# A change to a kernel

A Trainium2 kernel in raw Bass. Each change is traced through the code before it is run; then its result is given, and at the end why.

## The inputs

From the reference program:

~~~python
kernel_name = 'mk_macaron_d1_jaxref_r8_f1ea65'
~~~

The reference program's inputs, by name, type and shape:

~~~text
L0_attn_x: float32 [16, 512, 128]
L0_attn_w_q: float32 [128, 1024]
L0_attn_w_k: float32 [128, 1024]
L0_attn_w_v: float32 [128, 1024]
L0_attn_w_proj: float32 [1024, 128]
L0_attn_b_proj: float32 [128]
L0_attn_ln_gamma: float32 [128]
L0_attn_ln_beta: float32 [128]
L0_ffn_w_gate: float32 [352, 128]
L0_ffn_w_up: float32 [352, 128]
L0_ffn_w_down: float32 [128, 352]
~~~

## The kernel

This version passes the check below. Parts that the changes do not touch are left out, as marked.

~~~python
from contextlib import ExitStack
import concourse.bass as bass
from concourse import mybir
F32 = mybir.dt.float32
F32R = mybir.dt.float32r
I32 = mybir.dt.int32
ALU = mybir.AluOpType
ACT = mybir.ActivationFunctionType
AX = mybir.AxisListType
B, S, D = 16, 512, 128
NH, HD = 16, 64
PAIRS = NH // 2
NP = B * PAIRS
FF = 352
T = S // 128
BLK = 16
XB = D // BLK
HB = FF // BLK
FP = 384
FT = FP // 128
EXP_BITS = 0x40800000
ALPHA = 0.75 * 2.0 ** 22
BETA = 1.5 * 2.0 ** 22
# ... lines 24 to 28 left out
    def sb(self, name, shape, dt=F32):
        return self.ctx.enter_context(self.nc.sbuf_tensor(name, shape, dt))
    def ps(self, name, shape):
        return self.ctx.enter_context(self.nc.psum_tensor(name, shape, F32))
    def sem(self, name):
        return self.ctx.enter_context(self.nc.semaphore(name))
# ... lines 35 to 38 left out
class QuantSems:
    def __init__(self, mem, name):
# ... lines 41 to 44 left out
        self.exps = mem.sem(f"{name}_exps")
        self.magic = mem.sem(f"{name}_magic")
        self.added = mem.sem(f"{name}_added")
        self.grid = mem.sem(f"{name}_grid")
        self.quant = mem.sem(f"{name}_quant")
def make_program(nc, x_in, w_q, w_k, w_v, w_proj, b_proj, gamma_in, beta_in, w_gate, w_up, w_down, out):
    v, a, g, pe_ = nc.vector, nc.scalar, nc.gpsimd, nc.tensor
    x_g = x_in.rearrange("b (t p) d -> b p t d", p=128)
    out_g = out.rearrange("b (t p) d -> b p t d", p=128)
    with ExitStack() as whole:
        mem = Mem(nc, whole)
        ident = mem.sb("ident", [128, 128])
        neg_half = mem.sb("neg_half", [128, T])
        gamma = mem.sb("gamma", [128, D])
        beta = mem.sb("beta", [128, D])
# ... lines 60 to 67 stand in the diff
        s_const = mem.sem("s_const")
        s_wraw = mem.sem("s_wraw")
        def ffn_block(last):
            tag = "L" if last else "F"
            EPS2 = 1e-6 if last else 1e-5
            with ExitStack() as scope:
                m = Mem(nc, scope)
                two = range(2)
                xin = [m.sb(f"{tag}xin{i}", [128, T * D]) for i in two]
                xn = [m.sb(f"{tag}xn{i}", [128, T * D]) for i in two]
# ... lines 78 to 83 left out
                scale = [m.sb(f"{tag}scale{i}", [128, T * HB]) for i in two]
# ... lines 85 to 93 left out
                xout = [m.sb(f"{tag}xout{i}", [128, T * D]) for i in two]
# ... lines 95 to 191 left out
                def apply_norm(eng, srs, c, dst, src, i):
                    eng.wait_ge(srs, c + 1)
                    for t in range(T):
                        ins = v.tensor_scalar(dst[:, t * D:(t + 1) * D], src[:, t * D:(t + 1) * D],
                                              mean[i][:, t:t + 1], rstd[i][:, t:t + 1], ALU.subtract, ALU.mult)
                    return ins
                with nc.Block() as block:
                    @block.sync
                    def _(sp):
                        if not last:
                            wraw = h[1][:, 0:NW].rearrange("p (k f) -> p k f", k=3)
                            sp.wait_ge(s_pad, 1)
                            for k, w in enumerate((w_gate, w_up)):
                                sp.dma_start(wraw[:, k, 0:256].rearrange("p (t d) -> p t d", t=2),
                                             w[0:256, :].rearrange("(t p) d -> p t d", p=128)).then_inc(s_wraw, 16)
                                sp.dma_start(wraw[0:FF - 256, k, 256:384], w[256:FF, :]).then_inc(s_wraw, 16)
                            sp.dma_start(wraw[:, 2, 0:FF], w_down).then_inc(s_wraw, 16)
                            for i in two:
                                sp.dma_start(xin[i][:, :].rearrange("p (t d) -> p t d", t=T), x_g[i]).then_inc(s_x[i], 16)
# ... lines 211 to 231 stand in the diff
                            n = NW // BLK
                            src = h[1][:, 0:NW]
                            dve.wait_ge(s_wraw, 80)
                            quant_vector_a(dve, hs, n, 0, src, 1)
                            quant_vector_b(dve, hs, n, 0, 1)
                            quant_vector_c(dve, hs, n, 0, 1)
                            quant_vector_d(dve, hs, n, 0, 1)
# ... lines 239 to 245 stand in the diff
                                    norm_vector(dve, Y[:, bass.ds(2 * j + i, 1), :].rearrange("p o n -> p (o n)"), s_st2, s_mv2, 0, i)
                                for part in (aggr_vector, aggr_vector2, aggr_vector3, aggr_vector4):
                                    for i in two:
                                        part(dve, s_st2, s_mv2, s_ve2, 2 * j + i, EPS2, i)
                                for i in two:
                                    apply_norm(dve, s_rstd2, 2 * j + i, xn[i],
                                               Y[:, bass.ds(2 * j + i, 1), :].rearrange("p o n -> p (o n)"), i).then_inc(s_ln2, 1)
                                for i in two:
                                    dve.wait_ge(s_ln2, 2 * j + i + 1)
                                    v.tensor_tensor(xn[i][:, :].rearrange("p (t d) -> p t d", t=T),
                                                    xn[i][:, :].rearrange("p (t d) -> p t d", t=T),
                                                    gamma[:, :].rearrange("p (o d) -> p o d", o=1).broadcast_to([128, T, D]),
                                                    ALU.mult).then_inc(s_sc, 1)
                                for i in two:
                                    dve.wait_ge(s_sc, 6 * j + i + 1)
                                    v.tensor_tensor(xn[i][:, :].rearrange("p (t d) -> p t d", t=T),
                                                    xn[i][:, :].rearrange("p (t d) -> p t d", t=T),
                                                    beta[:, :].rearrange("p (o d) -> p o d", o=1).broadcast_to([128, T, D]),
# ... lines 264 to 272 stand in the diff
                                else:
                                    dve.wait_ge(s_x[i], 16 * (j + 1))
                                norm_vector(dve, xin[i], s_st, s_mv, 2 * j + i, i)
# ... lines 276 to 278 left out
                            for i in two:
                                if not last and not first:
                                    dve.wait_ge(s_hT_ps, 2 * j + i - 1)
                                    dve.wait_ge(s_y, 2 * j + i - 1)
                                apply_norm(dve, s_rstd, 2 * j + i, xn[i], xin[i], i).then_inc(s_xn, 1)
# ... lines 284 to 297 left out
                            for i in two:
                                for t in range(T):
                                    dve.wait_ge(s_silu, 8 * j + 4 * i + t + 1)
                                    v.tensor_tensor(h[i][:, t * FF:(t + 1) * FF], sg[i][:, t % 2, :],
                                                    pGU[:, t % 2, 1, 0:FF], ALU.mult).then_inc(s_h, 1)
# ... lines 303 to 313 left out
                            for i in two:
                                quant_vector_e(dve, hs, n, c + i, i)
                            for i in two:
# ... lines 317 to 323 stand in the diff
                            if not last:
# ... lines 325 to 331 stand in the diff
                                for i in two:
                                    apply_norm(dve, s_rstd2, 2 * j + i, xn[i], xout[i], i).then_inc(s_ln2, 1)
                        body(0, True)
                        with dve.Fori(1, B // 2) as j:
                            body(j, False)
                    @block.gpsimd
                    def _(pool):
                        if not last:
                            g.memset(h[1][:, :], 0.0).then_inc(s_pad, 1)
                            g.memset(ident[:, :], 0.0).then_inc(s_ident, 1)
                            g.memset(neg_half[:, :], -0.5).then_inc(s_ident, 1)
                            pool.wait_ge(s_ident, 2)
                            g.affine_select(out=ident[:, :], in_=ident[:, :], compare_op=ALU.not_equal, fill=1.0,
                                            base=0, pattern=[[-1, 128]], channel_multiplier=1).then_inc(s_ident, 1)
                        if not last:
# ... lines 347 to 353 stand in the diff
                        with pool.Fori(0, B // 2) as j:
                            if last:
                                for i in two:
# ... lines 357 to 411 left out
                    def _(pe):
# ... lines 413 to 424 left out
                        def body(j, first):
                            for i in two:
                                pe.wait_ge(xs.quant, 2 * j + i + 1)
                                if not first and not last:
                                    pe.wait_ge(s_hT, 2 * j + i - 1)
                                for t in range(T):
                                    ins = tr(pT[i][:, t * 128:(t + 1) * 128], hqT[i][:, 0, t * 128:(t + 1) * 128])
                                ins.then_inc(s_xqT_ps, 1)
                            for i in two:
                                pe.wait_ge(s_xqT, 2 * j + i + 1)
                                for t in range(T):
                                    if not (first and i == 0 and t < 2):
                                        pe.wait_ge(s_h, 8 * j + 4 * i + t - 1)
                                    for k in range(2):
                                        ins = pe_.matmul(pGU[:, t % 2, k, 0:FF], xqT[i][:, t * 128:(t + 1) * 128],
                                                         wguT[:, k, 0:FF], start=True, stop=True)
                                    ins.then_inc(s_gu, 1)
                            for i in two:
                                pe.wait_ge(hs.quant, 2 * j + W0 + i + 1)
                                for t in range(T):
                                    if not (first and i == 0 and t < 2):
                                        pe.wait_ge(s_hqT, 8 * j + 4 * i + t - 1)
                                    for c in range(FT):
                                        ins = tr(pH[t % 2][:, c * 128:(c + 1) * 128], q[i][:, t, c * 128:(c + 1) * 128])
                                    ins.then_inc(s_hqT_ps, 1)
                            for i in two:
                                for t in range(T):
                                    pe.wait_ge(s_hqT, 8 * j + 4 * i + t + 1)
                                    for c in range(FT):
                                        ins = pe_.matmul(pT[i][:, t * 128:(t + 1) * 128], hqT[i][:, c, t * 128:(t + 1) * 128],
                                                         wdT[:, c, :], start=c == 0, stop=c == FT - 1)
                                ins.then_inc(s_down, 1)
                            if not last:
                                for i in two:
                                    pe.wait_ge(s_ln2, 2 * j + i + 1)
                                    pe.wait_ge(s_res, 2 * j + i + 1)
                                    for t in range(T):
                                        ins = tr(pT[i][:, t * 128:(t + 1) * 128], xn[i][:, t * 128:(t + 1) * 128])
                                    ins.then_inc(s_hT_ps, 1)
                        body(0, True)
# ... lines 465 to 479 stand in the diff
        if not isinstance(count, int) or count > 0:
            eng.wait_ge(sem, count)
    def steps(eng, body):
        for j in range(LOOP.start):
# ... lines 484 to 518 stand in the diff
        s_xc = m.sem("s_xc")
        s_q = m.sem("s_q")
        s_k = m.sem("s_k")
# ... lines 522 to 684 stand in the diff
                def split_product(out, w, x):
# ... lines 686 to 777 stand in the diff
def kernel(**inputs):
    import numpy as _np
# ... lines 780 to 792 left out
~~~

## The check

Each version is built for the chip and then run in the instruction-level simulator with its race detector on. The run must end, and the outputs must be finite and agree with the reference within bounds. A version can fail by a data race, a semaphore race, a deadlock, NaN or inf, wrong values, a read of memory that it has not written, or a refusal by the build. The simulator fills memory that was never written with NaN and refuses most reads of bytes that still belong to an earlier tile.

## Change 1, to the kernel above

~~~diff
--- before.py
+++ after.py
@@ -60,8 +60,7 @@
         bproj = mem.sb("bproj", [128, D])
         wguT = mem.sb("wguT", [128, 2, FP])
         wdT = mem.sb("wdT", [128, FT, D])
-        wproj = mem.sb("wproj", [128, PAIRS, D])
-        X1 = mem.sb("X1", [128, B, T * D])
+        x1 = nc.dram_tensor("x1", (B, 128, T * D), F32, kind="Internal").ap()
         Y = mem.sb("Y", [128, B, T * D])
         xhT = mem.sb("xhT", [128, B * S])
         s_ident = mem.sem("s_ident")
@@ -211,21 +210,32 @@
                             sp.dma_start(gamma[:, :], gamma_in.rearrange("(a d) -> a d", a=1).broadcast_to([128, D])).then_inc(s_const, 16)
                             sp.dma_start(beta[:, :], beta_in.rearrange("(a d) -> a d", a=1).broadcast_to([128, D])).then_inc(s_const, 16)
                             sp.dma_start(bproj[:, :], b_proj.rearrange("(a d) -> a d", a=1).broadcast_to([128, D])).then_inc(s_const, 16)
-                            sp.dma_start(wproj[:, :, :], w_proj.rearrange("(j p) d -> p j d", p=128)).then_inc(s_const, 16)
-                            with sp.Fori(0, B // 2 - 1) as j:
-                                for i in two:
-                                    sp.wait_ge(s_res, 2 * j + i + 1)
+                            sp.wait_ge(s_const, 48)
+                        else:
+                            for i in two:
+                                sp.dma_start(xin[i][:, :], x1[i]).then_inc(s_x[i], 16)
+                        def store(k, i):
+                            if last:
+                                sp.dma_start(out_g[bass.ds(k, 1)].rearrange("o p t d -> (o p) t d"),
+                                             xout[i][:, :].rearrange("p (t d) -> p t d", t=T)).then_inc(s_out[i], 16)
+                            else:
+                                sp.dma_start(x1[bass.ds(k, 1)].rearrange("o p n -> (o p) n"),
+                                             xout[i][:, :]).then_inc(s_out[i], 16)
+                        with sp.Fori(0, B // 2 - 1) as j:
+                            for i in two:
+                                sp.wait_ge(s_res, 2 * j + i + 1)
+                                if last:
+                                    sp.dma_start(xin[i][:, :], x1[bass.ds(2 * j + i + 2, 1)]
+                                                 .rearrange("o p n -> (o p) n")).then_inc(s_x[i], 16)
+                                else:
                                     sp.dma_start(xin[i][:, :].rearrange("p (t d) -> p t d", t=T),
                                                  x_g[bass.ds(2 * j + i + 2, 1)].rearrange("o p t d -> (o p) t d")).then_inc(s_x[i], 16)
-                            sp.wait_ge(s_const, 64)
-                        else:
-                            with sp.Fori(0, B // 2) as j:
-                                for i in two:
-                                    sp.wait_ge(s_res, 2 * j + i + 1)
-                                    sp.dma_start(out_g[bass.ds(2 * j + i, 1)].rearrange("o p t d -> (o p) t d"),
-                                                 xout[i][:, :].rearrange("p (t d) -> p t d", t=T)).then_inc(s_out[i], 16)
-                            for i in two:
-                                sp.wait_ge(s_out[i], 16 * (B // 2))
+                                store(2 * j + i, i)
+                        for i in two:
+                            sp.wait_ge(s_res, B - 1 + i)
+                            store(B - 2 + i, i)
+                        for i in two:
+                            sp.wait_ge(s_out[i], 16 * (B // 2))
                     @block.vector
                     def _(dve):
                         if not last:
@@ -239,7 +249,7 @@
                             quant_vector_e(dve, hs, n, 0, 1)
                             quant_vector_f(dve, hs, n, 0, 1)
                         else:
-                            dve.wait_ge(s_const, 64)
+                            dve.wait_ge(s_const, 48)
                         def body(j, first):
                             if last:
                                 for i in two:
@@ -264,9 +274,8 @@
                                                     ALU.add).then_inc(s_sc, 1)
                                 for i in two:
                                     dve.wait_ge(s_sc, 6 * j + i + 3)
-                                    v.tensor_tensor(xin[i][:, :], xn[i][:, :],
-                                                    X1[:, bass.ds(2 * j + i, 1), :].rearrange("p o n -> p (o n)"),
-                                                    ALU.add).then_inc(s_sc, 1)
+                                    dve.wait_ge(s_x[i], 16 * (j + 1))
+                                    v.tensor_tensor(xin[i][:, :], xn[i][:, :], xin[i][:, :], ALU.add).then_inc(s_sc, 1)
                             for i in two:
                                 if last:
                                     dve.wait_ge(s_sc, 6 * j + i + 5)
@@ -317,7 +326,7 @@
                                 quant_vector_f(dve, hs, n, c + i, i)
                             for i in two:
                                 dve.wait_ge(s_down, 2 * j + i + 1)
-                                if last and not first:
+                                if not first:
                                     dve.wait_ge(s_out[i], 16 * j)
                                 v.scalar_tensor_tensor(xout[i][:, :], pT[i][:, :], 0.5, xin[i][:, :],
                                                        ALU.mult, ALU.add).then_inc(s_res, 1)
@@ -325,7 +334,6 @@
                                 for i in two:
                                     dve.wait_ge(s_res, 2 * j + i + 1)
                                     norm_vector(dve, xout[i], s_st2, s_mv2, 0, i)
-                                    v.tensor_copy(X1[:, bass.ds(2 * j + i, 1), :].rearrange("p o n -> p (o n)"), xout[i][:, :])
                                 for part in (aggr_vector, aggr_vector2, aggr_vector3, aggr_vector4):
                                     for i in two:
                                         part(dve, s_st2, s_mv2, s_ve2, 2 * j + i, EPS2, i)
@@ -347,7 +355,7 @@
                             quant_pool_a(pool, hs, NW // BLK, 0, h[1][:, 0:NW], 1)
                             quant_pool_b(pool, hs, NW // BLK, 0,
                                          blocks(q[1][:, :, :].rearrange("p t f -> p (t f)")[:, 0:NW]), 1)
-                            pool.wait_ge(s_const, 64)
+                            pool.wait_ge(s_const, 48)
                             pool.wait_ge(s_wT_ps, 3)
                         for i in two:
                             g.memset(q[i][:, :, FF:FP], 0.0)
@@ -465,15 +473,17 @@
                         with pe.Fori(1, B // 2) as j:
                             body(j, False)
         ffn_block(False)
-        attention(nc, w_q, w_k, w_v, ident, wproj, xhT, Y)
+        attention(nc, w_q, w_k, w_v, w_proj, ident, xhT, Y)
         ffn_block(True)
-def attention(nc, w_q, w_k, w_v, ident, wproj, xhT, Y):
+def attention(nc, w_q, w_k, w_v, w_proj, ident, xhT, Y):
     v, a, g, pe_ = nc.vector, nc.scalar, nc.gpsimd, nc.tensor
-    UNITS = 4 * NP
-    QT = 2
+    NX = 2 * NP
     KT = S // 128
+    UNITS = KT * NX
     LOOP = range(2, NP // 2)
     SCALE = float(HD) ** -0.5
+    VC = HD + 1
+    PC = D + 1
     def there(n, count):
         return not isinstance(n, int) or 0 <= n < count
     def wait(eng, sem, count):
@@ -484,35 +494,43 @@
             body(j)
         with eng.Fori(LOOP.start, LOOP.stop) as j:
             body(j)
-        for j in range(LOOP.stop, LOOP.stop + 2):
-            body(j)
+        body(LOOP.stop)
+    def half(hd):
+        return slice(64 * hd, 64 * hd + 64)
     with ExitStack() as scope:
         m = Mem(nc, scope)
         W = m.sb("W", [128, PAIRS, 3, 2, 128], F32R)
         wst = [m.sb(f"wst{i}", [128, 3, 2, 128], F32R) for i in range(2)]
+        wpa = m.sb("wpa", [VC, NH, PC])
         ones = m.sb("ones", [128, 1])
         xf = [m.sb(f"xf{i}", [128, S]) for i in range(2)]
         xc = [m.sb(f"xc{i}", [128, 2, S], F32R) for i in range(2)]
         QA = [m.sb(f"QA{i}", [128, 2, S], F32R) for i in range(2)]
+        QB = [m.sb(f"QB{i}", [128, 2, S], F32R) for i in range(2)]
         KA = [m.sb(f"KA{i}", [128, 2, S], F32R) for i in range(2)]
         KB = [m.sb(f"KB{i}", [128, 2, S], F32R) for i in range(2)]
-        V = [m.sb(f"V{i}", [128, KT, 128]) for i in range(2)]
-        E = [m.sb(f"E{i}", [128, QT, S]) for i in range(2)]
-        ET = [m.sb(f"ET{i}", [128, QT, KT * 128]) for i in range(2)]
-        O = [m.sb(f"O{i}", [128, KT, 128]) for i in range(2)]
-        OT = [m.sb(f"OT{i}", [128, S]) for i in range(2)]
-        nmax = m.sb("nmax", [128, 8, QT])
-        total = m.sb("total", [128, 8, QT])
-        recip = m.sb("recip", [128, 8, QT])
-        pS = [m.ps(f"pS{i}", [128, QT, S]) for i in range(2)]
-        pT = [m.ps(f"pTr{i}", [128, KT * 128]) for i in range(2)]
+        VA = [m.sb(f"VA{i}", [128, KT, 2, VC], F32R) for i in range(2)]
+        VB = [m.sb(f"VB{i}", [128, KT, 2, VC], F32R) for i in range(2)]
+        E = [m.sb(f"E{i}", [128, S]) for i in range(4)]
+        EH = [m.sb(f"EH{i}", [128, S], F32R) for i in range(4)]
+        EL = [m.sb(f"EL{i}", [128, S], F32R) for i in range(4)]
+        OT = [m.sb(f"OT{i}", [VC, S]) for i in range(2)]
+        nmax = [m.sb(f"nmax{i}", [128, KT]) for i in range(2)]
+        rcp = m.sb("rcp", [128, 4, 2])
+        pS = [m.ps(f"pS{i}", [128, S]) for i in range(2)]
+        pX = m.ps("pX", [128, 2, S])
+        pO = m.ps("pO", [128, S])
         pM = m.ps("pM", [128, S])
-        pO = m.ps("pO", [128, QT, 256])
+        pY = m.ps("pY", [128, 2, 256])
+        pR = m.ps("pR", [128, S])
         s_raw = m.sem("s_raw")
+        s_wp = m.sem("s_wp")
         s_whi = m.sem("s_whi")
         s_wsplit = m.sem("s_wsplit")
+        s_one = m.sem("s_one")
+        s_wpa = m.sem("s_wpa")
         s_zero = m.sem("s_zero")
-        s_one = m.sem("s_one")
+        s_ones = m.sem("s_ones")
         s_wst = [m.sem(f"s_wst{i}") for i in range(2)]
         s_xf = [m.sem(f"s_xf{i}") for i in range(2)]
         s_xhi = m.sem("s_xhi")
@@ -522,163 +540,190 @@
         s_v = m.sem("s_v")
         s_qhi = m.sem("s_qhi")
         s_khi = m.sem("s_khi")
+        s_vhi = m.sem("s_vhi")
         s_qlo = m.sem("s_qlo")
         s_klo = m.sem("s_klo")
-        s_kdup = [m.sem(f"s_kdup{i}") for i in range(2)]
-        s_vsaved = m.sem("s_vsaved")
+        s_vlo = m.sem("s_vlo")
+        s_xs = m.sem("s_xs")
+        s_max = m.sem("s_max")
+        s_mrow = m.sem("s_mrow")
+        s_mcopy = m.sem("s_mcopy")
         s_scores = m.sem("s_scores")
-        s_max = m.sem("s_max")
         s_exp = m.sem("s_exp")
-        s_tr = [m.sem(f"s_tr{i}") for i in range(QT)]
-        s_et = [m.sem(f"s_et{i}") for i in range(QT)]
+        s_eh = m.sem("s_eh")
+        s_el = m.sem("s_el")
         s_pv = m.sem("s_pv")
-        s_recip = m.sem("s_recip")
-        s_o = m.sem("s_o")
-        s_oT = m.sem("s_oT")
-        s_oTsaved = m.sem("s_oTsaved")
+        s_ot = m.sem("s_ot")
         s_proj = m.sem("s_proj")
+        s_rcp = m.sem("s_rcp")
         s_y = m.sem("s_yadd")
-        raw = [E[0], E[1], ET[0]]
+        raw = E + xf
         with nc.Block() as block:
             @block.sync
             def _(sp):
                 for k, w in enumerate((w_q, w_k, w_v)):
-                    sp.dma_start(raw[k][:, :, :].rearrange("p a n -> p (a n)"), w).then_inc(s_raw, 16)
-                sp.wait_ge(s_wsplit, 3)
+                    for c in range(2):
+                        sp.dma_start(raw[2 * k + c][:, :], w[:, c * 512:c * 512 + 512]).then_inc(s_raw, 16)
+                sp.wait_ge(s_wpa, 1)
+                sp.dma_start(wpa[0:HD, :, 0:D], w_proj.rearrange("(h p) d -> p h d", p=HD)).then_inc(s_wp, 16)
+                sp.wait_ge(s_wsplit, 6)
                 for i in range(2):
                     sp.dma_start(wst[i][:, :, :, :].bitcast(F32), W[:, i, :, :, :].bitcast(F32)).then_inc(s_wst[i], 16)
                     sp.dma_start(xf[i][:, :], xhT[:, 0:S]).then_inc(s_xf[i], 16)
-                def swap(i, par):
-                    for hd in range(2):
-                        sp.wait_ge(s_khi, 2 * i + 1 + hd)
-                        p, to = slice(64 * hd, 64 * hd + 64), slice(64 - 64 * hd, 128 - 64 * hd)
-                        sp.dma_start(KA[par][to, hd, :].bitcast(F32), KA[par][p, hd, :].bitcast(F32)).then_inc(s_kdup[par], 16)
+                sp.wait_ge(s_wp, 16)
                 with sp.Fori(0, NP // 2 - 1) as j:
                     for par in range(2):
                         i = 2 * j + par
-                        swap(i, par)
                         sp.wait_ge(s_v, i + 1)
                         sp.dma_start(wst[par][:, :, :, :].bitcast(F32),
                                      W[:, bass.ds((i + 2) % PAIRS, 1), :, :, :]
                                      .rearrange("p o k h n -> p (o k) h n").bitcast(F32)).then_inc(s_wst[par], 16)
                         sp.wait_ge(s_xc, i + 1)
                         sp.dma_start(xf[par][:, :], xhT[:, bass.ds(((j + 1) // 4) * S, S)]).then_inc(s_xf[par], 16)
-                for par in range(2):
-                    swap(NP - 2 + par, par)
             @block.gpsimd
             def _(pool):
                 g.memset(ones[:, :], 1.0).then_inc(s_one, 1)
+                pool.wait_ge(s_one, 1)
+                def split_hi(i, k, par):
+                    pool.wait_ge(s_xf[par], 16 * k)
+                    wait(pool, s_v, i - 1)
+                    g.tensor_tensor(xc[par][:, 0, :], xf[par][:, :], ones[:, :].broadcast_to([128, S]),
+                                    ALU.mult).then_inc(s_xhi, 1)
+                def split_lo(i, par):
+                    pool.wait_ge(s_xhi, i + 1)
+                    g.tensor_tensor(xc[par][:, 1, :], xf[par][:, :], xc[par][:, 0, :].bitcast(F32),
+                                    ALU.subtract).then_inc(s_xc, 1)
+                split_hi(0, 1, 0)
+                split_lo(0, 0)
                 def body(j):
                     for par in range(2):
                         i = 2 * j + par
-                        if there(i, NP):
-                            pool.wait_ge(s_xf[par], 16 * (j + 1))
-                            wait(pool, s_v, i - 1)
-                            g.tensor_tensor(xc[par][:, 0, :], xf[par][:, :], ones[:, :].broadcast_to([128, S]), ALU.mult).then_inc(s_xhi, 1)
-                            pool.wait_ge(s_xhi, i + 1)
-                            g.tensor_tensor(xc[par][:, 1, :], xf[par][:, :], xc[par][:, 0, :].bitcast(F32),
-                                            ALU.subtract).then_inc(s_xc, 1)
-                pool.wait_ge(s_one, 1)
-                body(0)
-                with pool.Fori(1, NP // 2) as j:
+                        for s in range(8):
+                            n = 8 * (i - 1) + s
+                            if there(n - 1, UNITS):
+                                u = (s - 1) % 4
+                                pool.wait_ge(s_eh, n)
+                                g.tensor_tensor(EL[u][:, :], E[u][:, :], EH[u][:, :].bitcast(F32),
+                                                ALU.subtract).then_inc(s_el, 1)
+                            if s == 1 and there(i + 1, NP):
+                                split_hi(i + 1, j + 1 + par, 1 - par)
+                            if s == 5 and there(i + 1, NP):
+                                split_lo(i + 1, 1 - par)
+                for j in range(LOOP.start):
                     body(j)
+                with pool.Fori(LOOP.start, LOOP.stop - 1) as j:
+                    body(j)
+                body(LOOP.stop - 1)
+                body(LOOP.stop)
             @block.scalar
             def _(act):
                 for k in range(3):
-                    act.wait_ge(s_raw, 48)
-                    a.activation(W[:, :, k, 0, :], raw[k][:, :, :].rearrange("p a (j n) -> p (a j) n", n=128),
-                                 ACT.Copy).then_inc(s_whi, 1)
+                    for c in range(2):
+                        act.wait_ge(s_raw, 96)
+                        a.activation(W[:, 4 * c:4 * c + 4, k, 0, :], raw[2 * k + c][:, :].rearrange("p (j n) -> p j n", n=128),
+                                     ACT.Copy).then_inc(s_whi, 1)
                 def body(j):
                     for par in range(2):
                         i = 2 * j + par
-                        for s in range(4):
-                            n = 4 * (i - 1) + s
-                            slot = 4 * par + s
-                            if there(n - 1, UNITS):
-                                u = (slot - 1) % 8
-                                act.wait_ge(s_max, n)
-                                wait(act, s_tr[1], n - 2)
-                                for t in range(QT):
-                                    ins = a.activation(E[u % 2][:, t, :], pS[u % 2][:, t, :], ACT.Exp,
-                                                       bias=nmax[:, u, t:t + 1], accum_out=total[:, u, t:t + 1])
-                                ins.then_inc(s_exp, 1)
-                            if there(n - 2, UNITS):
-                                u = (slot - 2) % 8
-                                act.wait_ge(s_tr[0], n - 1)
-                                wait(act, s_pv, n - 3)
-                                a.activation(ET[u % 2][:, 0, :], pT[0][:, :], ACT.Copy).then_inc(s_et[0], 1)
-                            if s == 0 and there(i, NP):
+                        for s in range(8):
+                            n = 8 * (i - 1) + s
+                            x = 2 * (i - 1) + s // 4
+                            if s % 4 == 3 and there(x - 1, NX):
+                                act.wait_ge(s_pv, 4 * x)
+                                wait(act, s_proj, 2 * x - 4)
+                                a.activation(OT[(s // 4 + 1) % 2][:, :], pO[0:VC, :], ACT.Copy).then_inc(s_ot, 1)
+                            if s % 4 == 3 and there(x + 1, NX):
+                                hd = (s // 4 + 1) % 2
+                                to = QB[1 - par if s == 3 else par]
+                                act.wait_ge(s_mrow, x + 2)
+                                row = 64 * (1 - hd)
+                                a.activation(to[row:row + 1, hd, :], pR[0:1, :], ACT.Copy).then_inc(s_mcopy, 1)
+                            if there(n, UNITS):
+                                act.wait_ge(s_scores, n + 1)
+                                wait(act, s_el, n - 3)
+                                a.activation(E[s % 4][:, :], pS[s % 2][:, :], ACT.Exp).then_inc(s_exp, 1)
+                            if s < 2 and there(i, NP):
                                 act.wait_ge(s_q, i + 1)
                                 for hd in range(2):
-                                    p = slice(64 * hd, 64 * hd + 64)
-                                    a.activation(QA[par][p, hd, :], pM[p, :], ACT.Copy, scale=SCALE).then_inc(s_qhi, 1)
-                            if s == 1 and there(i, NP):
+                                    a.activation((QA, QB)[s][par][half(hd), hd, :], pM[half(hd), :], ACT.Copy,
+                                                 scale=SCALE).then_inc(s_qhi, 1)
+                            if s in (2, 3) and there(i, NP):
                                 act.wait_ge(s_k, i + 1)
                                 for hd in range(2):
-                                    p = slice(64 * hd, 64 * hd + 64)
-                                    a.activation(KA[par][p, hd, :], pM[p, :], ACT.Copy).then_inc(s_khi, 1)
-                            if s == 2 and there(i - 3, NP):
-                                act.wait_ge(s_oT, i - 2)
-                                wait(act, s_proj, j - 2 + par)
-                                a.activation(OT[1 - par][:, :], pM[:, :], ACT.Copy).then_inc(s_oTsaved, 1)
-                            if s == 3 and there(i, NP):
+                                    to = half(hd) if s == 2 else half(1 - hd)
+                                    a.activation(KA[par][to, hd, :], pM[half(hd), :], ACT.Copy).then_inc(s_khi, 1)
+                            if s == 5 and there(i, NP):
                                 act.wait_ge(s_v, i + 1)
-                                wait(act, s_pv, 4 * (i - 1))
-                                a.activation(V[par][:, :, :].rearrange("p t n -> p (t n)"), pM[:, :],
-                                             ACT.Copy).then_inc(s_vsaved, 1)
+                                a.activation(VA[par][:, :, :, 0:HD],
+                                             pM[:, :].rearrange("p (t h d) -> p t h d", t=KT, h=2),
+                                             ACT.Copy).then_inc(s_vhi, 1)
                 steps(act, body)
             @block.vector
             def _(dve):
+                v.memset(wpa[:, :, :], 0.0).then_inc(s_zero, 1)
+                dve.wait_ge(s_zero, 1)
+                v.memset(wpa[HD:VC, :, D:PC], 1.0).then_inc(s_wpa, 1)
+                for k in range(3):
+                    for c in range(2):
+                        dve.wait_ge(s_whi, 2 * k + c + 1)
+                        v.tensor_tensor(W[:, 4 * c:4 * c + 4, k, 1, :], raw[2 * k + c][:, :].rearrange("p (j n) -> p j n", n=128),
+                                        W[:, 4 * c:4 * c + 4, k, 0, :].bitcast(F32), ALU.subtract).then_inc(s_wsplit, 1)
                 for i in range(2):
-                    v.memset(KB[i][64:128, 0, :].bitcast(F32), 0.0)
-                    v.memset(KB[i][0:64, 1, :].bitcast(F32), 0.0).then_inc(s_zero, 1)
-                for k in range(3):
-                    dve.wait_ge(s_whi, k + 1)
-                    v.tensor_tensor(W[:, :, k, 1, :], raw[k][:, :, :].rearrange("p a (j n) -> p (a j) n", n=128),
-                                    W[:, :, k, 0, :].bitcast(F32), ALU.subtract).then_inc(s_wsplit, 1)
-                def lo_parts(i, s_hi, s_lo, hi, dst, par, swap, scale):
+                    for t in (QB[i], KB[i]):
+                        v.memset(t[:, :, :].bitcast(F32), 0.0).then_inc(s_zero, 1)
+                    v.memset(VA[i][:, :, :, HD:VC].bitcast(F32), 1.0)
+                    v.memset(VB[i][:, :, :, HD:VC].bitcast(F32), 0.0)
+                dve.wait_ge(s_zero, 5)
+                for i in range(2):
                     for hd in range(2):
-                        p = slice(64 * hd, 64 * hd + 64)
-                        to = slice(64 - 64 * hd, 128 - 64 * hd) if swap else p
-                        dve.wait_ge(s_hi, 2 * i + 1 + hd)
-                        ins = v.scalar_tensor_tensor(dst[to, hd, :], pM[p, :], scale, hi[p, hd, :].bitcast(F32),
-                                                     ALU.mult, ALU.subtract)
+                        row = 64 * (1 - hd)
+                        v.memset(KB[i][row:row + 1, hd, :].bitcast(F32), 1.0).then_inc(s_ones, 1)
+                def lo_parts(i, s_hi, s_lo, hi, dst, swap, scale):
+                    dve.wait_ge(s_hi, 4 * i + 4)
+                    for hd in range(2):
+                        ins = v.scalar_tensor_tensor(dst[half(1 - hd if swap else hd), hd, :], pM[half(hd), :], scale,
+                                                     hi[half(hd), hd, :].bitcast(F32), ALU.mult, ALU.subtract)
                     ins.then_inc(s_lo, 1)
                 def body(j):
                     for par in range(2):
                         i = 2 * j + par
-                        for s in range(4):
-                            n = 4 * (i - 1) + s
-                            slot = 4 * par + s
-                            if there(n - 4, UNITS):
-                                u = (slot - 4) % 8
-                                hd, half = (s // 2), s % 2
-                                dve.wait_ge(s_pv, n - 3)
-                                dve.wait_ge(s_exp, n - 3)
-                                v.reciprocal(recip[:, u, :], total[:, u, :]).then_inc(s_recip, 1)
-                            if there(n, UNITS):
-                                dve.wait_ge(s_scores, n + 1)
-                                v.tensor_reduce(nmax[:, slot, :], pS[slot % 2][:, :, :], AX.X, ALU.max,
+                        for s in range(8):
+                            n = 8 * (i - 1) + s
+                            x = 2 * (i - 1) + s // 4
+                            c = 2 * (x - 2) + s % 4 // 2
+                            b = 2 * (s // 4) + s % 4 // 2
+                            if there(n - 1, UNITS):
+                                u = (s - 1) % 4
+                                dve.wait_ge(s_exp, n)
+                                wait(dve, s_pv, n - 4)
+                                v.tensor_copy(EH[u][:, :], E[u][:, :]).then_inc(s_eh, 1)
+                            if s % 2 == 0 and there(x - 2, NX):
+                                dve.wait_ge(s_proj, c + 1)
+                                v.reciprocal(rcp[:, b, :], pY[:, :, D]).then_inc(s_rcp, 1)
+                            if s % 4 in (1, 2) and there(x + 1, NX):
+                                u = s % 4 - 1
+                                dve.wait_ge(s_xs, 2 * (x + 1) + u + 1)
+                                wait(dve, s_mrow, x)
+                                v.tensor_reduce(nmax[(s // 4 + 1) % 2][:, 2 * u:2 * u + 2], pX[:, :, :], AX.X, ALU.max,
                                                 negate=True).then_inc(s_max, 1)
-                            if there(n - 4, UNITS):
-                                dve.wait_ge(s_recip, n - 3)
-                                wait(dve, s_oT, i - 3)
-                                v.tensor_tensor(O[par][:, QT * half:QT * half + QT, 64 * hd:64 * hd + 64],
-                                                pO[:, :, 0:64],
-                                                recip[:, u, :].rearrange("p (t o) -> p t o", o=1)
-                                                .broadcast_to([128, QT, 64]), ALU.mult).then_inc(s_o, 1)
-                            if there(n - 2, UNITS):
-                                u = (slot - 2) % 8
-                                dve.wait_ge(s_tr[1], n - 1)
-                                v.tensor_copy(ET[u % 2][:, 1, :], pT[1][:, :]).then_inc(s_et[1], 1)
-                            if s == 0 and there(i, NP):
-                                lo_parts(i, s_qhi, s_qlo, QA[par], QA[par], par, True, SCALE)
                             if s == 1 and there(i, NP):
-                                lo_parts(i, s_khi, s_klo, KA[par], KB[par], par, False, 1.0)
-                            if s == 3 and par == 0 and there(j - 2, NP // 2):
-                                dve.wait_ge(s_proj, j - 1)
-                                row = Y[:, bass.ds((j - 2) // 4, 1), :].rearrange("p o n -> p (o n)")
-                                v.tensor_tensor(row, pM[:, :], row, ALU.add).then_inc(s_y, 1)
+                                lo_parts(i, s_qhi, s_qlo, QA[par], QA[par], True, SCALE)
+                            if s == 3 and there(i, NP):
+                                lo_parts(i, s_khi, s_klo, KA[par], KB[par], False, 1.0)
+                            if s % 2 == 0 and there(x - 2, NX):
+                                dve.wait_ge(s_rcp, c + 1)
+                                wait(dve, s_y, c - 1)
+                                for t in range(2):
+                                    row = Y[:, bass.ds((i - 2) // 8 if isinstance(j, int) else (j - 1) // 4, 1),
+                                            (2 * (s % 4 // 2) + t) * D:(2 * (s % 4 // 2) + t + 1) * D].rearrange("p o d -> p (o d)")
+                                    ins = v.scalar_tensor_tensor(row, pY[:, t, 0:D], rcp[:, b, t:t + 1], row,
+                                                                 ALU.mult, ALU.add)
+                                ins.then_inc(s_y, 1)
+                            if s == 5 and there(i, NP):
+                                dve.wait_ge(s_vhi, i + 1)
+                                v.tensor_tensor(VB[par][:, :, :, 0:HD],
+                                                pM[:, :].rearrange("p (t h d) -> p t h d", t=KT, h=2),
+                                                VA[par][:, :, :, 0:HD].bitcast(F32), ALU.subtract).then_inc(s_vlo, 1)
                 steps(dve, body)
             @block.tensor
             def _(pe):
@@ -686,92 +731,86 @@
                     for n, (k, l) in enumerate(((0, 0), (0, 1), (1, 0))):
                         ins = pe_.matmul(out, w[k], x[l], start=n == 0, stop=n == 2)
                     return ins
-                pe.wait_ge(s_zero, 2)
+                pe.wait_ge(s_ones, 4)
+                pe.wait_ge(s_wp, 16)
+                pe.wait_ge(s_wpa, 1)
                 def body(j):
                     for par in range(2):
                         i = 2 * j + par
                         xs = [xc[par][:, k, :] for k in range(2)]
-                        for s in range(4):
-                            n = 4 * (i - 1) + s
-                            slot = 4 * par + s
+                        for s in range(8):
+                            n = 8 * (i - 1) + s
+                            x = 2 * (i - 1) + s // 4
+                            if s % 4 == 3 and there(x + 1, NX):
+                                pe.wait_ge(s_max, 2 * (x + 2))
+                                wait(pe, s_mcopy, x + 1)
+                                for t in range(KT):
+                                    ins = pe_.transpose(pR[0:1, t * 128:(t + 1) * 128],
+                                                        nmax[(s // 4 + 1) % 2][:, t:t + 1], ident[:, :])
+                                ins.then_inc(s_mrow, 1)
+                            if s % 2 == 0 and there(x - 2, NX):
+                                c = 2 * (x - 2) + s % 4 // 2
+                                pe.wait_ge(s_ot, x - 1)
+                                wait(pe, s_y, c)
+                                for t in range(2):
+                                    q0 = (2 * (s % 4 // 2) + t) * 128
+                                    ins = pe_.matmul(pY[:, t, 0:PC], OT[s // 4][:, q0:q0 + 128],
+                                                     wpa[:, bass.ds((x - 2) % NH, 1), :].rearrange("p o d -> p (o d)"),
+                                                     start=True, stop=True)
+                                ins.then_inc(s_proj, 1)
                             if there(n, UNITS):
-                                hd, half, pp = s // 2, s % 2, 1 - par
+                                hd, kt, pp = s // 4, s % 4, 1 - par
                                 if s == 0:
-                                    pe.wait_ge(s_qlo, i)
+                                    pe.wait_ge(s_qhi, 4 * i)
                                     pe.wait_ge(s_klo, i)
-                                    pe.wait_ge(s_kdup[pp], 32 * (j + par))
+                                if kt == 0:
+                                    pe.wait_ge(s_mcopy, x + 1)
                                 wait(pe, s_exp, n - 1)
-                                for t in range(QT):
-                                    qt = QT * half + t
-                                    qa = QA[pp][:, hd, qt * 128:(qt + 1) * 128]
-                                    pe_.matmul(pS[slot % 2][:, t, :], qa, KA[pp][:, hd, :], start=True, stop=False)
-                                    ins = pe_.matmul(pS[slot % 2][:, t, :], qa, KB[pp][:, hd, :], start=False, stop=True)
-                                ins.then_inc(s_scores, 1)
-                            if there(n - 2, UNITS):
-                                u = (slot - 2) % 8
-                                pe.wait_ge(s_exp, n - 1)
-                                for t in range(QT):
-                                    wait(pe, s_et[t], n - 2)
-                                    for kt in range(KT):
-                                        ins = pe_.transpose(pT[t][:, kt * 128:(kt + 1) * 128],
-                                                            E[u % 2][:, t, kt * 128:(kt + 1) * 128], ident[:, :])
-                                    ins.then_inc(s_tr[t], 1)
+                                cols = slice(kt * 128, kt * 128 + 128)
+                                pe_.matmul(pS[s % 2][:, :], KA[pp][:, hd, cols], QA[pp][:, hd, :], start=True, stop=False)
+                                pe_.matmul(pS[s % 2][:, :], KB[pp][:, hd, cols], QB[pp][:, hd, :], start=False,
+                                           stop=True).then_inc(s_scores, 1)
                             if s == 0 and there(i, NP):
                                 pe.wait_ge(s_wst[par], 16 * (j + 1))
                                 pe.wait_ge(s_xc, i + 1)
-                                wait(pe, s_vsaved, i)
-                                if par == 1:
-                                    wait(pe, s_y, j - 1)
+                                wait(pe, s_vlo, i)
                                 split_product(pM[:, :], [wst[par][:, 0, k, :] for k in range(2)], xs).then_inc(s_q, 1)
-                            if s == 1 and there(i, NP):
+                            if s == 2 and there(i, NP):
                                 pe.wait_ge(s_qlo, i + 1)
+                                pe.wait_ge(s_qhi, 4 * i + 4)
                                 split_product(pM[:, :], [wst[par][:, 1, k, :] for k in range(2)], xs).then_inc(s_k, 1)
-                            if s == 2 and there(i - 3, NP):
-                                pe.wait_ge(s_o, 4 * (i - 2))
-                                if there(i, NP):
-                                    pe.wait_ge(s_klo, i + 1)
-                                else:
-                                    pe.wait_ge(s_vsaved, NP)
-                                    pe.wait_ge(s_oTsaved, i - 3)
-                                    pe.wait_ge(s_y, j - 2 + par)
-                                for t in range(KT):
-                                    ins = pe_.transpose(pM[:, t * 128:(t + 1) * 128], O[1 - par][:, t, :], ident[:, :])
-                                ins.then_inc(s_oT, 1)
-                            if s == 3 and there(i, NP):
-                                wait(pe, s_oTsaved, i - 2)
-                                if not there(i - 3, NP):
-                                    pe.wait_ge(s_klo, i + 1)
+                            if s == 4 and there(i, NP):
+                                pe.wait_ge(s_klo, i + 1)
+                                pe.wait_ge(s_khi, 4 * i + 4)
                                 for t in range(KT):
                                     ins = split_product(pM[:, t * 128:(t + 1) * 128],
                                                         [xc[par][:, k, t * 128:(t + 1) * 128] for k in range(2)],
                                                         [wst[par][:, 2, k, :] for k in range(2)])
                                 ins.then_inc(s_v, 1)
                             if there(n - 3, UNITS):
-                                u = (slot - 3) % 8
-                                hd, half = u // 2 % 2, u % 2
-                                pp = 1 - par if s == 3 else par
-                                for t in range(QT):
-                                    pe.wait_ge(s_et[t], n - 2)
-                                if s == 3:
-                                    pe.wait_ge(s_vsaved, i)
-                                wait(pe, s_o, n - 3)
-                                for t in range(QT):
-                                    for kt in range(KT):
-                                        ins = pe_.matmul(pO[:, t, 0:64], ET[u % 2][:, t, kt * 128:(kt + 1) * 128],
-                                                         V[pp][:, kt, hd * 64:hd * 64 + 64],
-                                                         start=kt == 0, stop=kt == KT - 1)
-                                ins.then_inc(s_pv, 1)
-                            if s == 3 and par == 0 and there(j - 2, NP // 2):
-                                if there(i, NP):
-                                    pe.wait_ge(s_vsaved, i + 1)
-                                pe.wait_ge(s_oTsaved, i - 2)
-                                pr = (2 * (j - 2)) % PAIRS
-                                for t in range(KT):
-                                    for k in range(2):
-                                        ins = pe_.matmul(pM[:, t * 128:(t + 1) * 128], OT[k][:, t * 128:(t + 1) * 128],
-                                                         wproj[:, bass.ds(pr + k, 1), :].rearrange("p o d -> p (o d)"),
-                                                         start=k == 0, stop=k == 1)
-                                ins.then_inc(s_proj, 1)
+                                u, kt = (s - 3) % 8, (s - 3) % 4
+                                hd, pp = u // 4, (par if s < 3 else 1 - par)
+                                pe.wait_ge(s_el, n - 2)
+                                if u == 0:
+                                    pe.wait_ge(s_vlo, i)
+                                if kt == 0:
+                                    wait(pe, s_ot, x if s % 4 == 3 else x - 1)
+                                lhs = (VB[pp][:, kt, hd, :], VA[pp][:, kt, hd, :])
+                                pe_.matmul(pO[0:VC, :], lhs[1], EH[kt][:, :], start=kt == 0, stop=False)
+                                pe_.matmul(pO[0:VC, :], lhs[1], EL[kt][:, :], start=False, stop=False)
+                                pe_.matmul(pO[0:VC, :], lhs[0], EH[kt][:, :], start=False,
+                                           stop=kt == KT - 1).then_inc(s_pv, 1)
+                            if s % 4 < 2 and there(x + 1, NX):
+                                hd, pp = (s // 4 + 1) % 2, (1 - par if s < 4 else par)
+                                if s == 4:
+                                    pe.wait_ge(s_qlo, i + 1)
+                                    pe.wait_ge(s_khi, 4 * i + 4)
+                                wait(pe, s_max, 2 * (x + 1) + s % 4)
+                                for t in range(2):
+                                    q0 = (2 * (s % 4) + t) * 128
+                                    ins = pe_.matmul(pX[:, t, :], QA[pp][:, hd, q0:q0 + 128], KA[pp][:, hd, :],
+                                                     start=True, stop=True)
+                                ins.then_inc(s_xs, 1)
                 steps(pe, body)
 _INS = ["L0_attn_x", "L0_attn_w_q", "L0_attn_w_k", "L0_attn_w_v", "L0_attn_w_proj", "L0_attn_b_proj",
         "L0_attn_ln_gamma", "L0_attn_ln_beta", "L0_ffn_w_gate", "L0_ffn_w_up", "L0_ffn_w_down"]
~~~

### Trace

1. Hunks in order.
- H1: drops SBUF `wproj` and `X1`; adds DRAM `x1` of shape (16,128,512).
- H2: FFN sync queue. `s_const` 64 becomes 48; the last block loads `xin[i]` from `x1`; both blocks store `xout[i]` with `s_out[i]`.
- H3, H7: dve and pool wait `s_const` 48.
- H4: the residual add reads `xin[i]` in place after `s_x[i]`.
- H5: the `s_out[i]` wait applies to both blocks.
- H6: the `X1` copy is removed.
- H8: `attention` takes `w_proj`; NX=256, UNITS=1024, VC=65, PC=129.
- H9: one tail body; new or reshaped `wpa`, `QB`, `VA`, `VB`, `E`, `EH`, `EL`, `OT`, `nmax`, `rcp`, PSUM `pS`, `pX`, `pO`, `pY`, `pR`, and semaphores.
- H10: sync, pool, act and dve programs of attention rewritten; `raw = E + xf`; the `s_kdup` swap is gone.
- H11: the PE program rewritten.

2. FFN queue. `s_const` gets three DMAs, 48, matching all waits. Load of batch 2j+i+2 into `xin[i]` and store of `xout[i]` follow `sp.wait_ge(s_res, 2 * j + i + 1)`. The next write of `xout[i]` waits `s_out[i] >= 16*j`. Stores per i number 7+1=8, total 128 = `16 * (B // 2)`. That final wait closes the `x1` write before the last block reads it. The in-place add waits `s_x[i] >= 16*(j+1)`. The last block's act and pool programs are mostly left out.

3. Space. Per partition in attention, in KiB: W 24, wst 6, wpa 8.06, xf 4, xc 8, QA/QB/KA/KB 32, VA/VB 8.1, E/EH/EL 24, OT 4, about 118.3. Persistent: Y 32, xhT 32, wguT 3, wdT 1.5, others about 2. The total near 189 lies under the ≈208 KiB that the Trainium skill, "SBUF — State Buffer", gives as usable. PSUM: pS 2, pX 2, pO, pM, pY, pR 1 each, exactly 8 banks.

4. Prologue. `s_raw` counts six DMAs and act waits for all 96. `xf` is reloaded after `s_wsplit >= 6`, the last read of `raw`. The `wpa` DMA waits `s_wpa`, which follows `s_zero >= 1`. `s_zero` totals 1+4=5; `s_ones` totals 4. `QB` and `KB` are zeroed whole; `QA` and `KA` get both halves written (s=0 plus swapped lo; s=2 and s=3).

5. Is the zeroing of `QB` ordered before act writes it? Act writes `QB[0]` at i=0, s=1 after `s_q >= 1`; PE starts after `s_ones >= 4`, whose memsets follow `dve.wait_ge(s_zero, 5)`. Closed.

6. Are the ones columns ordered? `v.memset(VA[i][:, :, :, HD:VC].bitcast(F32), 1.0)` and the `VB` one carry no increment. For i=0 they precede the counted `QB[1]` memset on the vector queue. For i=1 they come after the fifth `s_zero` increment, so the wait on 5 does not name them; only the later `s_ones` memsets follow. The Trainium skill, "PSUM — Partial Sum Buffer", states the vector queue is strict FIFO. The passing code used the same pattern, but the support here is that later increments from this engine, `s_ones` and `s_vlo`, lie between the memset and PE's first read of `VA[1]` at i=2, s=3. This rests on in-order retirement.

7. `pM` chain. Q matmul (s=0) waits `s_vlo >= i`; dve's `VB` op itself waited `s_vhi`. Act reads `pM` at s=0,1, dve after `s_qhi >= 4i+4`. K waits `s_qlo`, `s_qhi`; V waits `s_klo`, `s_khi`. Act and dve never share the bank at once.

8. Overwrite of `QA[par]`/`QB[par]` at step i. Their last readers are the scores of step i-1 up to s=7, issued before Q matmul i. The Trainium skill, "TensorE: Matmul & The Clock Gate", states matmuls finish in program order, so `s_q >= i+1` covers them. `VA[par]` at s=5 follows `s_v >= i+1` (s=4), after the last PV of pair i-2 at s=2. `EH[u]` waits `s_pv >= n-4`; `EL` follows `s_eh`; `E[s%4]` waits `s_el >= n-3`.

9. Max path, i=0. s=4: x=-1, PE waits `s_qlo 1`, `s_khi 4`, `s_max 0`; `s_xs`=1. Dve s=5 waits 1, reduces, `s_max`=1. PE s=5 waits `s_max >= 1`, `s_xs`=2; dve s=6 gives 2. PE s=7 waits 2, transposes, `s_mrow`=1. Act s=7 waits `x+2`=1 and writes `QB[0]` row 64, hd 0. Step 1, s=0 waits `s_mcopy >= 1`. At s=3 of step i, head 1 of pair i-1 goes to `QB[1-par]` row 0, matched by the `KB` one in row 0. `nmax` reuse waits `s_mrow >= x`, the transpose of head x-1; `pR` reuse waits `s_mcopy >= x+1`. Row overwrite two pairs later follows a later transpose.

10. Arithmetic. KA=[Khi;Khi] against QA=[Qhi;Qlo], plus KB·QB = Klo·Qhi − max. PV adds hi·hi, hi·lo, lo·hi; row 64 is the sum. `wpa` row 64, column 128 carries it into `pY[:, t, D]`. Dividing each head by its own sum after projection is linear and right.

11. `pO` and `OT`. Head x's PV starts at s%4==3 waiting `s_ot >= x`; kt==0 only occurs there. Act copies head x-1 after `s_pv >= 4x`, whose last PV (n-3 at the preceding s) waits `s_el`. `OT[(x-1)%2]` reuse needs projection of head x-3, counts up to 2x-4. Projection of head x-2 waits `s_ot >= x-1`, `s_y >= c`. `Y` read-modify-write on the same rows two counts back waits `s_y >= c-1`; `rcp[:, b]` reuse four counts back is behind the same chain.

12. Cycle test around s=3, middle trip. PE: `s_max 2(x+2)` needs dve s=2, which first needs `s_exp >= n`, then `s_proj` from PE s=2, all earlier. Act s=3 needs `s_pv 4x` from PE s=2, which needs `s_el` from pool s=0. Pool `split_hi(i+1)` at s=1 needs `s_v >= i` (earlier step) and `xf`, reloaded after `s_xc >= i`. Count k: `j+1+par` for pair i+1 gives floor((i+1)/2)+1, correct. `xc[1-par]` readers end with V(i-1), covered by `s_v >= i`. No cycle appears.

13. Tail. j=64: i=128 runs units 1016..1023; i=129, s=0..2 finish PV 1021..1023; s=3 copies head 255 (x=256); s=4,6 project x-2=255. Batch `(i-2)//8`=15. In the loop `(j-1)//4` equals (2j+par-2)//8. Pool covers EL 1023 at i=129, s=0. Counts end even.

14. Operand legality. Memsets and act writes start at partitions 0 or 64. `lo_parts` reads `pM` and `hi` on the same half. Matmuls with K=65, M=65, N=129 fp32 and a [128,1] transpose into one partition fit one bank. The float32r matmul with M=65 and a register-indexed `wpa` moving operand: the Trainium skill states no rule against them beyond noting float32r forces full column groups. The ones of `VA`/`KB` are written through an F32 view of float32r tiles, as before for zeros. `x1` with a dynamic slice is a plain DMA.

15. Weighing. No certain fault was found. The build carries some risk in step 14. The riskiest new access is PE reading the ones column of `VA[1]`, closed through queue order and `pe.wait_ge(s_ones, 4)`; next is the in-place `xin` add, closed by `dve.wait_ge(s_x[i], 16 * (j + 1))`. The forecast is a pass.

Verdict before the run: it passes the check (chance of passing: 57 in 100).

### Result

The version passed the check.

## Why change 1 passed

A near version failed with a data race:

~~~text
PsumBankConflict: PSUM bank conflict (core 0): DVE READ(pM) and the earlier Activation READ(pM) both use PSUM bank 5, partitions 0-31, and nothing orders them: the earlier instruction is Activation instruction #205 and engine DVE is only synchronized with Activation instructions through #203.
Prior Instruction I-1278 : ACT Activation wait:S[s_q]>=1 out=[dt.float32r@QB0_set:[[1024, 64], [1, 512]]] in=[dt.float32@pM_set:[[512, 64], [1, 512]], 0, 0.125, 0] func=ActivationFunctionType.Copy  update:S[s_qhi]++1
[cut]
~~~

From that version to this one:

~~~diff
--- before.py
+++ after.py
@@ -680,6 +680,6 @@
                         v.memset(KB[i][row:row + 1, hd, :].bitcast(F32), 1.0).then_inc(s_ones, 1)
                 def lo_parts(i, s_hi, s_lo, hi, dst, swap, scale):
+                    dve.wait_ge(s_hi, 4 * i + 4)
                     for hd in range(2):
-                        dve.wait_ge(s_hi, 4 * i + 1 + hd)
                         ins = v.scalar_tensor_tensor(dst[half(1 - hd if swap else hd), hd, :], pM[half(hd), :], scale,
                                                      hi[half(hd), hd, :].bitcast(F32), ALU.mult, ALU.subtract)
~~~

The tightest place is the single bank `pM`, read by both ScalarE and VectorE after each Q or K matmul. The change doubles the ScalarE reads: for Q, two copies into `QA` at s=0 and two into `QB` at s=1, each doing `then_inc(s_qhi, 1)`, so four counts per pair. The line `dve.wait_ge(s_hi, 4 * i + 4)` at the head of `lo_parts` holds VectorE off `pM` until all four copies have completed.

The near version waited `4 * i + 1 + hd`. At i=0, hd=0 that is count 1, which covers only the first `QA` copy, the `hi` data that VectorE reads. The message names the prior instruction as the `QB0_set` copy from `pM` with `wait:S[s_q]>=1`, partitions 0-31: that is count 3, two past what VectorE had waited for, matching "#205" against "through #203".

The rule comes from the message and from the Trainium skill, "PSUM — Partial Sum Buffer", which agree: two engines on one bank and quadrant at once collide, even read against read. Before the change, `2 * i + 1 + hd` sufficed because ScalarE read each half of `pM` once, so the wait for half hd covered the only copy in those quadrants.

The trace in hindsight. Step 7 decided it: "dve after `s_qhi >= 4i+4`", closing both engines' reads of `pM`; it did not state the read-against-read rule.

Step 6's "For i=0 they precede the counted `QB[1]` memset" is right. Step 9's "`s_max 0`" is an empty wait: `wait` emits nothing for a count that is not above 0. Step 12's "`s_el` from pool s=0" is right: PE at s=2 waits `s_el >= n-2`, and pool reaches that count at s=0, where its own n is two lower.

The result settles step 14's build doubts and step 6's ones-column ordering for the simulator; the chip was not run.

To carry over. When a change adds ScalarE reads of a PSUM bank that VectorE also reads, check that VectorE's waits cover, directly or through another engine's waits, every earlier ScalarE read of that bank and quadrant, not only the copy whose output it consumes.
